# A change to a kernel

A Trainium2 kernel in raw Bass for eight cores. Each change is traced through the code before it is run; then its result is given, and at the end why.

## The inputs

From the reference program:

~~~python
kernel_name = 'mk_seq_postln_d1_jaxref_2048_ff2b0a'
def setup_inputs(seed: int = 0):
    np.random.seed(seed)
    _w = jnp.asarray
    def _L0_attn_setup():
        import jax, jax.numpy as jnp
        import numpy as np
        H = 16
        KVH = 4
        D = 128
        HID = 2048
        EPS = 1e-06
        GROUPS = H // KVH
        def elu_plus_one(x):
            return jax.nn.elu(x) + 1.0
        def _repeat_kv(x, b, s):
            x = x.reshape(b, s, KVH, 1, D)
            x = jnp.broadcast_to(x, (b, s, KVH, GROUPS, D))
            return x.reshape(b, s, H * D)
        def _split_heads(x, b, s, nh):
            return x.reshape(b, s, nh, D).transpose(0, 2, 1, 3)
        key = jax.random.key(seed)
        ks = jax.random.split(key, 8)
        s = 0.02
        return {'hidden_states': jax.random.normal(ks[0], (2, 4096, HID), jnp.float32), 'Wq': jax.random.normal(ks[1], (H * D, HID), jnp.float32) * s, 'bq': jnp.zeros((H * D,), jnp.float32), 'Wk': jax.random.normal(ks[2], (KVH * D, HID), jnp.float32) * s, 'bk': jnp.zeros((KVH * D,), jnp.float32), 'Wv': jax.random.normal(ks[3], (KVH * D, HID), jnp.float32) * s, 'bv': jnp.zeros((KVH * D,), jnp.float32), 'Wo': jax.random.normal(ks[4], (HID, H * D), jnp.float32) * s}
    _L0_attn_in = _L0_attn_setup()
    def _L0_ffn_setup():
        import jax, jax.numpy as jnp
        import numpy as np
        D_MODEL = 2048
        D_FF = 8192
        def absmean_quant(w):
            scale = jnp.mean(jnp.abs(w))
            mask = (jnp.abs(w) >= scale * 0.7).astype(w.dtype)
            return jnp.sign(w) * mask
        key = jax.random.key(seed)
        k_x, k_w1, k_w2 = jax.random.split(key, 3)
        x = jax.random.normal(k_x, (4, 4096, D_MODEL), dtype=jnp.float32)
        w1 = jax.random.normal(k_w1, (D_FF, D_MODEL), dtype=jnp.float32)
        b1 = jnp.zeros((D_FF,), dtype=jnp.float32)
        w2 = jax.random.normal(k_w2, (D_MODEL, D_FF), dtype=jnp.float32)
        b2 = jnp.zeros((D_MODEL,), dtype=jnp.float32)
        return {'x': x, 'w1': w1, 'b1': b1, 'w2': w2, 'b2': b2}
    _L0_ffn_in = _L0_ffn_setup()
    _d = {
        "L0_attn_hidden_states": _L0_attn_in["hidden_states"],
        "L0_attn_Wq": _L0_attn_in["Wq"],
        "L0_attn_bq": _L0_attn_in["bq"],
        "L0_attn_Wk": _L0_attn_in["Wk"],
        "L0_attn_bk": _L0_attn_in["bk"],
        "L0_attn_Wv": _L0_attn_in["Wv"],
        "L0_attn_bv": _L0_attn_in["bv"],
        "L0_attn_Wo": _L0_attn_in["Wo"],
        "L0_ffn_w1": _L0_ffn_in["w1"],
        "L0_ffn_b1": _L0_ffn_in["b1"],
        "L0_ffn_w2": _L0_ffn_in["w2"],
        "L0_ffn_b2": _L0_ffn_in["b2"],
    }
    _x0 = _d["L0_attn_hidden_states"]
    _d["L0_attn_hidden_states"] = jax.random.normal(jax.random.fold_in(jax.random.key(seed), 1), (4, 4096, 2048), dtype=_x0.dtype)
    del _x0
    return _d
~~~

## The kernel

This version passes the check below. Parts that the changes do not touch are left out, as marked.

~~~python
import contextlib
import numpy as np
import concourse.bass as bass
import concourse.mybir as mybir
from concourse.bass_utils import run_bass_kernel_spmd
F32 = mybir.dt.float32
BF16 = mybir.dt.bfloat16
# ... lines 8 to 13 stand in the diff
EPS_LN = 1e-5
CBAR = float(np.float32(0.7978845608))
K2048 = CBAR * 2048.0
C24 = float(2.0 ** -24)
# ... lines 18 to 20 left out
KB = 1024
# ... lines 22 to 60 left out
W1_PRE = 4
PRE_ITEM = [48, 52, 56, 60]
# ... lines 63 to 70 stand in the diff
    def din(name, shape):
        return nc.dram_tensor(name, shape, F32, kind="ExternalInput").ap()
# ... lines 73 to 85 left out
    out = nc.dram_tensor("out", [2048, 2048], F32, kind="ExternalOutput").ap()
    x1s = nc.dram_tensor("x1s", [16, 128, 2048], F32, kind="Internal").ap()
# ... lines 88 to 93 stand in the diff
    MA = nc.alloc_sbuf_tensor("MA", [128, 4096], F32)
    MB = nc.alloc_sbuf_tensor("MB", [128, 4096], F32)
    MC = nc.alloc_sbuf_tensor("MC", [128, 3072], F32)
    r1, r1f = R1.ap(), R1.bitcast(F32).ap()
    r3, r3f, r38 = R3.ap(), R3.bitcast(F32).ap(), R3.bitcast(FP8).ap()
    r18 = R1.bitcast(FP8).ap()
    rw, rwf, rw8 = RW.ap(), RW.bitcast(F32).ap(), RW.bitcast(FP8).ap()
    maf, mab = MA.ap(), MA.bitcast(BF16).ap()
    mbf, mbb, mb8 = MB.ap(), MB.bitcast(BF16).ap(), MB.bitcast(FP8).ap()
# ... lines 103 to 108 stand in the diff
    bq_sb = nc.alloc_sbuf_tensor("bq_sb", [128, 16], F32).ap()
    bq1_sb = nc.alloc_sbuf_tensor("bq1_sb", [128, 16], F32).ap()
    b1_sb = nc.alloc_sbuf_tensor("b1_sb", [128, 64], F32).ap()
    stats = nc.alloc_sbuf_tensor("stats", [128, 8 * 24], F32).ap()
    mv = nc.alloc_sbuf_tensor("mv", [128, 16], F32).ap()
    lnv = nc.alloc_sbuf_tensor("lnv", [128, 8], F32).ap()
    rstd = nc.alloc_sbuf_tensor("rstd", [128, 8], F32).ap()
    thr = nc.alloc_sbuf_tensor("thr", [128, 8], F32).ap()
# ... lines 117 to 122 stand in the diff
    def x_oth(blk, dc):
        return r3[:, blk * 8192 + dc * 512: blk * 8192 + (dc + 1) * 512]
    def x_own(t, dc):
        return r1[:, t * 8192 + dc * 512: t * 8192 + (dc + 1) * 512]
    def x_quarter(blk, q):
        base = r3 if blk < 4 else r1
# ... lines 129 to 134 left out
    def stage(j):
        return maf[:, j * 2048:(j + 1) * 2048] if j < 2 else mbf[:, 0:2048]
# ... lines 137 to 178 left out
    def wo_sb(ic, g):
        base, o = (rw, 0) if g < 2 else (r1, 0)
        o += ic * 1024 + (g % 2) * 512
        return base[:, o:o + 512]
    def wo_pair(half, pr):
        base, o = (rw, 0) if half == 0 else (r1, 0)
# ... lines 185 to 190 left out
    def w1q_sb(k):
        return mc8[:, (k % 4) * 2048:(k % 4 + 1) * 2048]
# ... lines 193 to 209 stand in the diff
    def b_raw(k, i):
        base, o = raw_at(k, i)
        return {"r3": r38, "mb": mb8, "r1": r18}[base][:, o:o + 2 * KB]
    def b_s1(k):
        return r38[:, (48 + 2 * k) * KB:(50 + 2 * k) * KB]
    def b_s6(k):
# ... lines 216 to 260 stand in the diff
        return zrow(tt)[:, g * 512:(g + 1) * 512]
    def st2(c, g):
# ... lines 263 to 281 left out
    def hb_half(P, half):
        base, o = (rw, 13312) if P == 0 else (r1, 30720)
# ... lines 284 to 290 left out
    def sems(name, n):
        return [sem(f"{name}{i}") for i in range(n)]
    d_bq, d_b1, d_bk, d_bv, d_b2 = [sem(n) for n in ("d_bq", "d_b1", "d_bk", "d_bv", "d_b2")]
    d_wk, d_wv, d_x0, d_xq = sems("d_wk", 4), sems("d_wv", 4), sems("d_x0_", 4), sems("d_xq", 4)
    d_x = sems("d_x", 8)
    d_st = sems("d_st", 3)
    d_h = sems("d_h", 3)
    d_wq = sems("d_wq", 3)
# ... lines 299 to 319 stand in the diff
    def n_m(u, i):
        return 7 * (u - NU_CL) + i
# ... lines 322 to 327 left out
    HF, H21, H12, H22 = range(1, 5)
    def n_h(u, i):
        return 4 * u + i
    def n_hs(j):
        return 16 * (j + 1)
# ... lines 333 to 345 left out
    def w_half(u):
        return w_tile(NW_FULL + u // 2)[:, (u % 2) * 1024:(u % 2 + 1) * 1024]
# ... lines 348 to 371 stand in the diff
    C_BASE = [sum(4 if m in CLASSICAL else 12 for m in range(n)) for n in range(NQ2 + 1)]
    T_BASE = [sum(n_prod(y // 4) for y in range(x)) for x in range(65)]
# ... lines 374 to 383 left out
    STRASSEN_X = [x for x in range(64) if x // 4 not in CLASSICAL]
    def n_as(x, i):
        return 4 * STRASSEN_X.index(x) + i
    def n_bz(n):
        return 4 * (n + 1)
# ... lines 389 to 406 stand in the diff
        e.dma_start(out=bvbc, in_=bv).then_inc(d_bv, 16)
        e.dma_start(out=bq_sb, in_=bq).then_inc(d_bq, 16)
# ... lines 409 to 411 left out
        def load_w(i):
            if W_PREV[i] >= 0:
                e.wait_ge(a_abs, W_PREV[i] + 1)
            e.dma_start(out=stage(w_slot(i)), in_=w_tile(i)).then_inc(d_st[w_slot(i)], 16)
# ... lines 416 to 445 left out
        def load_pre(r):
            if r == 0:
                e.wait_ge(a_abs, NW_ALL)
            elif r == 1:
                e.wait_ge(d_x1[2], 16 * 5)
            else:
                e.wait_ge(v_p2, r - 1)
# ... lines 453 to 493 stand in the diff
                    load_half(h + 3)
            if u == PRE_U0 - 1:
                load_pre(0)
                load_pre(1)
            if 1 <= u <= 59:
                load_w1(4 + u)
# ... lines 500 to 540 stand in the diff
            if q >= 1:
                e.dma_start(out=rw[:, q * 2048:(q + 1) * 2048], in_=wkh[q]).then_inc(d_wk[q], 16)
# ... lines 543 to 548 left out
        e.affine_select(ident, ident, pattern=[[-1, 128]], compare_op=ALU.is_equal, fill=0.0,
                        base=0, channel_multiplier=1).then_inc(p_id)
# ... lines 551 to 585 left out
        def sum_block(j, i):
            a11, a12 = w_half_block(2 * j, 0), w_half_block(2 * j, 1)
            a21, a22 = w_half_block(2 * j + 1, 0), w_half_block(2 * j + 1, 1)
            if i == Q5:
# ... lines 590 to 593 left out
                if j >= 4:
                    e.wait_ge(t_m, n_m(2 * (j - 2) + 1, M3))
                e.tensor_tensor(w_sum(j, 0), a11, a12, ALU.add, saturate=False).then_inc(p_q)
            else:
                if i == Q1:
                    if j < 3:
                        e.wait_ge(v_w1, 2 * j + 2)
                    else:
                        e.wait_ge(p_w1, n_w1(2 * j + 1))
                x, y, op, k = {Q1: (a11, a22, ALU.add, 1), Q6: (a21, a11, ALU.subtract, 2),
                               Q7: (a12, a22, ALU.subtract, 3), Q2: (a21, a22, ALU.add, 4)}[i]
# ... lines 605 to 619 stand in the diff
            j, P = u // 2, u % 2
            if j + 1 < 32:
                if j + 1 >= 3:
                    join_w1(2 * (j + 1) + P)
                for i in (Q5,) if P == 0 else (Q1, Q6, Q7, Q2):
                    sum_block(j + 1, i)
# ... lines 626 to 659 stand in the diff
            e.wait_ge(v_sv, sc + 1)
            for h in range(4):
# ... lines 662 to 854 left out
        def bank_free(n, i):
            m = P_BASE[n] + i
            if m >= 8:
                e.wait_ge(v_c, n_free(m - 8))
            elif m == 0:
                e.wait_ge(v_q, n_q(62, VC22))
            elif m == 1:
                e.wait_ge(a_c, n_c(63, C1))
                e.wait_ge(v_q, n_q(63, VF2))
            elif m == 2:
                e.wait_ge(a_c, n_c(63, C4))
            elif m == 3:
                e.wait_ge(a_c, n_c(63, C5))
            else:
# ... lines 869 to 889 stand in the diff
                for o in range(2):
                    i = 2 * tt + o
                    if s == 0:
                        bank_free(n, i)
                    for kk in range(2):
                        for fh in range(2):
                            for j in range(4):
                                b = kk * 2048 + fh * 1024 + j * 256 + tt * 128
                                ins = e.matmul(PB[z_bank(n, i)], a_raw(x)[:, b:b + 128],
                                               b_raw(2 * s + kk, 2 * o + fh)[:, j * 512:(j + 1) * 512],
                                               start=(s == 0 and kk + fh + j == 0),
                                               stop=(s == 3 and kk + fh + j == 5))
# ... lines 902 to 915 stand in the diff
                        e.wait_ge(v_as, n_as(x, a))
# ... lines 917 to 930 left out
                ins.then_inc(t_z)
# ... lines 932 to 937 left out
    def vector_program(e):
        e.wait_ge(d_wk[0], 16)
        e.tensor_copy(rw[:, 0:2048], stage(0)).then_inc(v_wk)
        e.wait_ge(v_wk, 1)
# ... lines 942 to 947 stand in the diff
        e.wait_ge(d_bk, 16)
# ... lines 949 to 955 stand in the diff
            e.wait_ge(t_k, sc + 1)
# ... lines 957 to 961 left out
        def make_sk(sc):
            e.wait_ge(v_kb, sc + 1)
            e.wait_ge(a_e, sc + 1)
# ... lines 965 to 1037 left out
        def ternary_w1(k):
# ... lines 1039 to 1044 left out
            e.wait_ge(v_b, k + 1)
            e.scalar_tensor_tensor(w1q_sb(k), stage(k % 2), thr[:, 1:2], b8t,
                                   ALU.is_ge, ALU.subtract, saturate=False).then_inc(v_w1)
        def mask_w1(k):
# ... lines 1049 to 1051 left out
            else:
                e.wait_ge(t_m, n_m(2 * (k // 2 - 2) + 1, M3))
            e.tensor_scalar(w1q_u(k), stage(k % 2), thr[:, 0:1], BITS_N, ALU.is_le, ALU.mult)
            if k == 6:
# ... lines 1056 to 1074 stand in the diff
            e.wait_ge(v_y, j + 1)
            e.bn_stats(st(c, g), yslot(c)[:, g * 512:(g + 1) * 512]).then_inc(v_bn)
            if j in ENDS:
                e.wait_ge(v_bn, j + 1)
                if c >= 2:
                    e.wait_ge(a_rs, c - 1)
                e.bn_aggr(mv[:, 2 * (c % 2):2 * (c % 2) + 2], st_all(c)).then_inc(v_ag)
        def finish_chunk(c):
            e.wait_ge(a_rs, c + 1)
            e.tensor_scalar(yslot(c), yslot(c), mv[:, 2 * (c % 2):2 * (c % 2) + 1],
                            rstd[:, c % 2:c % 2 + 1], ALU.subtract, ALU.mult).then_inc(v_x1)
# ... lines 1086 to 1133 left out
        for u in range(NU_CL, NU):
# ... lines 1135 to 1148 left out
            e.tensor_tensor(tq(u, 0), PB[m_bank(u, M6)], tq(u, 0), ALU.add).then_inc(v_q)
            e.wait_ge(t_m, n_m(u, M7))
            e.wait_ge(v_q, n_q(u, VF2))
            e.tensor_tensor(tq(u, 3), PB[m_bank(u, M7)], tq(u, 3), ALU.add).then_inc(v_q)
            e.wait_ge(t_m, n_m(u, M2))
            e.tensor_tensor(tq(u, 1), PB[m_bank(u, M2)], tq(u, 1), ALU.add).then_inc(v_q)
            e.wait_ge(v_q, n_q(u, VH1))
            e.tensor_tensor(tq(u, 0), tq(u, 0), PB[m_bank(u, M2)], ALU.subtract).then_inc(v_q)
            if u == THR2_QUAD - 1:
                begin_threshold(1)
            if 0 <= u - PRE_U0 < N_PRE:
                mask_w2(u - PRE_U0)
            if u == 63:
                mask_w2(26)
# ... lines 1163 to 1170 stand in the diff
                            ALU.add).then_inc(v_as)
# ... lines 1172 to 1189 stand in the diff
            e.bn_stats(st2(c, g), cslot(n, tt, o)).then_inc(v_bz)
        def post_classical(n):
            e.wait_ge(d_zp, n_zp(n))
            for i in range(4):
                e.wait_ge(t_z, T_BASE[4 * n + 3] + i + 1)
                c = cslot(n, i // 2, i % 2)
                e.tensor_tensor(c, PB[z_bank(n, i)], c, ALU.add).then_inc(v_c)
                if i >= 1:
                    stats_of(n, (i - 1) // 2, (i - 1) % 2, i)
                if n >= 8 and i == 3:
                    aggregate(n, 0)
            stats_of(n, 1, 1, 4)
            if n >= 8:
                aggregate(n, 1)
# ... lines 1204 to 1247 left out
        def normalise_z(n, tt):
            t = 2 * (n - 8) + tt
            e.wait_ge(v_lt, t + 1)
            e.wait_ge(a_rs2, t + 1)
            for o, m in ((0, 2048),) if t < 15 else ((0, 1024), (1024, 1024)):
                z = zrow(tt)[:, o:o + m]
                e.tensor_scalar(z, z, mv[:, 2 * tt:2 * tt + 1], rstd[:, tt:tt + 1],
                                ALU.subtract, ALU.mult).then_inc(v_ln)
        e.wait_ge(v_q, n_q(NU - 1, VC22))
        for x in range(64):
            n = x // 4
            if x + 1 in STRASSEN_X:
                a_sums(x + 1)
# ... lines 1261 to 1297 stand in the diff
        def abs_tile(i):
            j = w_slot(i)
            e.wait_ge(d_st[j], N_W[i])
            e.activation(stage(j), stage(j), AF.Abs, accum_out=wsum[:, i:i + 1]).then_inc(a_abs)
        def abs_half(u):
            e.wait_ge(d_h[u % 3], 16 * (u // 3 + 1))
            i = NW_FULL + u
            e.activation(stage_half(u), stage_half(u), AF.Abs, accum_out=wsum[:, i:i + 1]).then_inc(a_abs)
        e.wait_ge(v_init, 6)
# ... lines 1307 to 1336 left out
        def chunk_rstd(c):
# ... lines 1338 to 1342 left out
            e.activation(lnv[:, c % 2:c % 2 + 1], mv[:, 2 * (c % 2) + 1:2 * (c % 2) + 2], AF.Ln,
                         bias=c_eps_ln).then_inc(a_ls)
            e.wait_ge(a_ls, c + 1)
            e.activation(rstd[:, c % 2:c % 2 + 1], lnv[:, c % 2:c % 2 + 1], AF.Exp,
                         scale=-0.5).then_inc(a_rs)
# ... lines 1348 to 1367 left out
        def gelu(u, half, par, src):
# ... lines 1369 to 1373 left out
            e.activation(hb(P, half, par), src.rearrange("p (qd t) -> p qd t", qd=2), AF.Gelu,
                         bias=b1_sb[:, 2 * j + par:2 * j + par + 1]).then_inc(a_h)
# ... lines 1376 to 1385 left out
                abs_half(h)
        def neg_w2(r):
# ... lines 1388 to 1402 stand in the diff
                e.wait_ge(a_h, n_h(u - 2, H22))
            e.activation(tq(u, slot), PB[m_bank(u, i)], AF.Copy).then_inc(a_c)
        for u in range(NU_CL, NU):
            halves = list(w_behind_u(u))
            if u > NU_CL:
                e.wait_ge(v_q, n_q(u - 1, VC12))
# ... lines 1409 to 1430 left out
        e.wait_ge(v_q, n_q(NU - 1, VC12))
        gelu(NU - 1, 1, 0, tq(NU - 1, 2))
        e.wait_ge(v_q, n_q(NU - 1, VC22))
        gelu(NU - 1, 1, 1, tq(NU - 1, 0))
        store_hid(NU - 1, 1)
        def prefill(n):
            p, t = n // 8, n % 8
            if n == 0:
# ... lines 1439 to 1451 stand in the diff
                c = 2 * t + tt
                e.dma_start(out=zrow(tt)[:, p * 1024:(p + 1) * 1024],
                            in_=x1s[c, :, p * 1024:(p + 1) * 1024]).then_inc(d_zp, 16)
                if p == 1:
                    e.dma_start(out=zrow(tt)[:, 0:1024], in_=zs[c, :, 0:1024]).then_inc(d_zp, 16)
        def store_z(n):
            e.wait_ge(v_c, C_BASE[n + 1])
            for tt in range(2):
                e.dma_start(out=zs[2 * n + tt, :, 0:1024], in_=zrow(tt)[:, 0:1024]).then_inc(d_zs, 16)
        def rstd_z(t):
            tt = t % 2
            e.wait_ge(v_lt, t + 1)
            if t >= 2:
                e.wait_ge(v_ln, t - 1)
            else:
                e.wait_ge(v_x1, NCH)
            e.activation(lnv[:, tt:tt + 1], mv[:, 2 * tt + 1:2 * tt + 2], AF.Ln, bias=c_eps_ln).then_inc(a_ls2)
            e.wait_ge(a_ls2, t + 1)
            e.activation(rstd[:, tt:tt + 1], lnv[:, tt:tt + 1], AF.Exp, scale=-0.5).then_inc(a_rs2)
        def store_out(t):
            for o, m in ((0, 2048),) if t < 15 else ((0, 1024), (1024, 1024)):
# ... lines 1473 to 1486 stand in the diff
            rstd_z(2 * (n - 8) + 1)
            store_out(2 * (n - 8))
# ... lines 1489 to 1500 left out
def kernel(L0_attn_hidden_states, L0_attn_Wq, L0_attn_bq, L0_attn_Wk,
# ... lines 1502 to 1514 left out
    w2_h = contig(f32(L0_ffn_w2).T.reshape(16, 4, 128, 4, 512).transpose(3, 0, 2, 1, 4)
# ... lines 1516 to 1541 left out
~~~

## The check

Each version is built for the chip and then run in the instruction-level simulator with its race detector on. The run must end, and the outputs must be finite and agree with the reference within bounds. A version can fail by a data race, a semaphore race, a deadlock, NaN or inf, wrong values, a read of memory that it has not written, or a refusal by the build. The simulator fills memory that was never written with NaN and refuses most reads of bytes that still belong to an earlier tile.

## Change 1, to the kernel above

~~~diff
--- before.py
+++ after.py
@@ -8,6 +8,7 @@
 FP8 = mybir.dt.float8e4
 U8 = mybir.dt.uint8
 I32 = mybir.dt.int32
+U16 = mybir.dt.uint16
 AF = mybir.ActivationFunctionType
 ALU = mybir.AluOpType
 EPS_ATTN = 1e-6
@@ -63,8 +64,11 @@
 N_PRE = 26
 PRE_U0 = 38
 NQ2 = 16
-CLASSICAL = (0, 1, 8)
+CLASSICAL = (0, 1)
+X_CODE = 6
 BITS_P, BITS_N = 56.0, 184.0
+STEP = 16.0
+OFFSET = float(0x2020)
 def build_nc():
     nc = bass.Bass("TRN2", target_bir_lowering=False)
     es = contextlib.ExitStack()
@@ -88,6 +92,7 @@
     hd = nc.dram_tensor("hd", [8, 128, 64 * 256], BF16, kind="Internal").ap()
     zs = nc.dram_tensor("zs", [16, 128, 2048], F32, kind="Internal").ap()
     w2qd = nc.dram_tensor("w2qd", [64, 128, 2048], FP8, kind="Internal").ap()
+    w2sd = nc.dram_tensor("w2sd", [24, 128, 2048], FP8, kind="Internal").ap()
     R1 = nc.alloc_sbuf_tensor("R1", [128, 32768], BF16)
     R3 = nc.alloc_sbuf_tensor("R3", [128, 32768], BF16)
     RW = nc.alloc_sbuf_tensor("RW", [128, 16384], BF16)
@@ -103,6 +108,7 @@
     mcf, mcb, mc8 = MC.ap(), MC.bitcast(BF16).ap(), MC.bitcast(FP8).ap()
     r1u, r3u, rwu, mbu, mcu = [t.bitcast(U8).ap() for t in (R1, R3, RW, MB, MC)]
     r1i, r3i, rwi, mbi, mci = [t.bitcast(I32).ap() for t in (R1, R3, RW, MB, MC)]
+    r1h, mch = R1.bitcast(U16).ap(), MC.bitcast(U16).ap()
     ident = nc.alloc_sbuf_tensor("ident", [128, 128], BF16).ap()
     kvsb = nc.alloc_sbuf_tensor("kvsb", [128, 512], BF16).ap()
     ksrep = nc.alloc_sbuf_tensor("ksrep", [128, 512], BF16).ap()
@@ -117,6 +123,7 @@
     c_none = nc.alloc_sbuf_tensor("c_none", [128, 1], F32).ap()
     c_eps_at = nc.alloc_sbuf_tensor("c_eps_at", [128, 1], F32).ap()
     c_eps_ln = nc.alloc_sbuf_tensor("c_eps_ln", [128, 1], F32).ap()
+    c_pair = nc.alloc_sbuf_tensor("c_pair", [128, 1], F32).ap()
     PBt = [nc.alloc_psum_tensor(f"PB{i}", [128, 512], F32) for i in range(8)]
     PB = [t.ap() for t in PBt]
     PBb = [t.bitcast(BF16).ap() for t in PBt]
@@ -193,17 +200,15 @@
     def w2_tile(r):
         pair, k, i = r // 32, (r % 32) // 4, r % 4
         return w2h[2 * pair + i // 2, 2 * k + i % 2]
-    def pm_u(i):
-        return mbu[:, 8 * KB:10 * KB] if i % 2 == 0 else mcu[:, 8 * KB:10 * KB]
-    def pm_i(i):
-        return mbi[:, 2 * KB:2 * KB + 512] if i % 2 == 0 else mci[:, 2 * KB:2 * KB + 512]
+    pm1_u, pm1_i = mbu[:, 8 * KB:10 * KB], mbi[:, 2 * KB:2 * KB + 512]
+    pm2_u, pm2_i = mcu[:, 8 * KB:10 * KB], mci[:, 2 * KB:2 * KB + 512]
     def w1q_u(k):
         return mcu[:, (k % 4) * 2048:(k % 4 + 1) * 2048]
     def w1q_i(k):
         return mci[:, (k % 4) * 512:(k % 4 + 1) * 512]
     def raw_at(k, i):
         if k == 0:
-            return ("mb", (10 + 2 * i) * KB) if i < 3 else ("r1", 58 * KB)
+            return "mb", (8 + 2 * i) * KB
         if k == 2:
             return "mb", 2 * i * KB
         return "r3", (0, 16, 0, 24, 32, 40, 0, 8)[k] * KB + 2 * i * KB
@@ -216,45 +221,51 @@
         return rw8[:, 2 * k * KB:2 * (k + 1) * KB]
     def b_s7(k):
         return rw8[:, (16 + 2 * k) * KB:(18 + 2 * k) * KB]
-    def w2_ma(r):
-        return r - N_PRE if r < 28 else r - 27
     def w2_stage(r):
-        if r < N_PRE or r == 28:
-            return mbf[:, 0:2048] if r % 2 == 0 and r != 28 else r1f[:, 12288:14336]
-        j = w2_ma(r) % 2
-        return maf[:, j * 2048:(j + 1) * 2048]
-    def w2_dst_u(r):
         if r < N_PRE:
-            return rwu[:, 30 * KB:32 * KB] if r % 2 == 0 else r1u[:, 56 * KB:58 * KB]
+            return mbf[:, 0:2048] if r % 2 == 0 else r1f[:, 12288:14336]
+        return maf[:, (r % 2) * 2048:(r % 2 + 1) * 2048]
+    def w2_at(r):
+        if r < N_PRE:
+            return ("rw", 30 * KB) if r % 2 == 0 else ("r1", 56 * KB)
         if r < 32:
-            o = raw_at((r % 32) // 4, r % 4)[1]
-            return r3u[:, o:o + 2 * KB]
-        return mcu[:, (r % 4) * 2 * KB:(r % 4 + 1) * 2 * KB]
-    def w2_dst_i(r):
-        if r < N_PRE:
-            return rwi[:, 7680:8192] if r % 2 == 0 else r1i[:, 14336:14848]
-        if r < 32:
-            o = raw_at((r % 32) // 4, r % 4)[1] // 4
-            return r3i[:, o:o + 512]
-        return mci[:, (r % 4) * 512:(r % 4 + 1) * 512]
-    def w2_dst_8(r):
-        if r < N_PRE:
-            return rw8[:, 30 * KB:32 * KB] if r % 2 == 0 else r18[:, 56 * KB:58 * KB]
-        return mc8[:, (r % 4) * 2 * KB:(r % 4 + 1) * 2 * KB]
-    def a_slot(x):
-        return r1[:, (x % 3) * 7168:(x % 3 + 1) * 7168]
+            return "r3", raw_at(r // 4, r % 4)[1]
+        k, i = r // 4, r % 4
+        if k % 2 == 1:
+            return "mc", 2 * i * KB
+        return "r1", (48, 50, 56, 58)[i] * KB
+    def w2_u(r):
+        base, o = w2_at(r)
+        return {"rw": rwu, "r1": r1u, "r3": r3u, "mc": mcu}[base][:, o:o + 2 * KB]
+    def w2_i(r):
+        base, o = w2_at(r)
+        return {"rw": rwi, "r1": r1i, "r3": r3i, "mc": mci}[base][:, o // 4:o // 4 + 512]
+    def w2_8(r):
+        base, o = w2_at(r)
+        return {"rw": rw8, "r1": r18, "r3": r38, "mc": mc8}[base][:, o:o + 2 * KB]
+    def w2_h(r):
+        base, o = w2_at(r)
+        return {"r1": r1h, "mc": mch}[base][:, o // 2:o // 2 + 1024]
+    def dsum_u(j):
+        return r1u[:, (60 + 2 * j) * KB:(62 + 2 * j) * KB]
+    def dsum_i(j):
+        return r1i[:, (15 + j // 2) * KB + (j % 2) * 512:(15 + j // 2) * KB + (j % 2) * 512 + 512]
+    def dsum_8(j):
+        return r18[:, (60 + 2 * j) * KB:(62 + 2 * j) * KB]
     def a_raw(x):
-        return a_slot(x)[:, 0:4096]
+        return r1[:, (x % 4) * 4096:(x % 4 + 1) * 4096]
     def a_view(x):
         return a_raw(x).rearrange("p (kk fh j t) -> p kk fh j t", kk=2, fh=2, j=4)
     def a_part(x, fh, tt):
         return a_view(x)[:, :, fh, :, tt * 128:(tt + 1) * 128]
     def a_25(x):
-        return a_slot(x)[:, 4096:6144]
+        o = 16384 + (x % 2) * 3072
+        return r1[:, o:o + 2048]
     def a_1(x):
-        return a_slot(x)[:, 6144:7168]
+        o = 18432 + (x % 2) * 3072
+        return r1[:, o:o + 1024]
     def zrow(tt):
-        o = 10752 + tt * 2048
+        o = 11264 + tt * 2048
         return r1f[:, o:o + 2048]
     def cslot(n, tt, o):
         g = 2 * (n // 8) + o
@@ -299,21 +310,22 @@
     d_wo = sems("d_wo", 2)
     d_yi, d_y, d_x1 = sems("d_yi", 3), sems("d_y", 3), sems("d_x1_", 3)
     d_hs = sems("d_hs", 4)
-    d_ha = sems("d_ha", 3)
-    d_w2f, d_t2 = sems("d_w2f", 4), sems("d_t2_", 4)
-    d_br = sems("d_br", 4)
+    d_ha = sems("d_ha", 4)
+    d_w2f, d_t2 = sems("d_w2f", 4), sems("d_t2_", 2)
+    d_cs, d_ds = sems("d_cs", 8), sems("d_ds", 2)
+    d_br, d_bs = sems("d_br", 4), sems("d_bs", 4)
     d_zp, d_zs, d_out = sem("d_zp"), sem("d_zs"), sem("d_out")
     t_k, t_v, t_kv, t_q, t_n, t_qk, t_wo, t_tr, t_thr, t_cl, t_m, t_z = [
         sem(n) for n in ("t_k", "t_v", "t_kv", "t_q", "t_n", "t_qk", "t_wo", "t_tr", "t_thr",
                          "t_cl", "t_m", "t_z")]
     (v_init, v_kb, v_sk, v_sv, v_kvev, v_m, v_sq, v_at, v_y, v_bn, v_ag, v_x1, v_xb, v_thr,
-     v_b, v_w1, v_p2, v_c, v_bz, v_ln, v_lt, v_bs, v_q, v_wk, v_as, v_s) = [
+     v_b, v_w1, v_p2, v_c, v_bz, v_ln, v_lt, v_bs, v_q, v_wk, v_as, v_s, v_d) = [
         sem(n) for n in ("v_init", "v_kb", "v_sk", "v_sv", "v_kvev", "v_m", "v_sq", "v_at", "v_y",
                          "v_bn", "v_ag", "v_x1", "v_xb", "v_thr", "v_b", "v_w1", "v_p2", "v_c",
-                         "v_bz", "v_ln", "v_lt", "v_bs", "v_q", "v_wk", "v_as", "v_s")]
-    a_e, a_abs, a_eq, a_l, a_r, a_x1T, a_ls, a_rs, a_h, a_c, a_ls2, a_rs2, a_n1, a_n2 = [
+                         "v_bz", "v_ln", "v_lt", "v_bs", "v_q", "v_wk", "v_as", "v_s", "v_d")]
+    a_e, a_abs, a_eq, a_l, a_r, a_x1T, a_ls, a_rs, a_h, a_c, a_ls2, a_rs2, a_n1, a_n2, a_cv = [
         sem(n) for n in ("a_e", "a_abs", "a_eq", "a_l", "a_r", "a_x1T", "a_ls", "a_rs", "a_h",
-                         "a_c", "a_ls2", "a_rs2", "a_n1", "a_n2")]
+                         "a_c", "a_ls2", "a_rs2", "a_n1", "a_n2", "a_cv")]
     p_id, p_b2, p_bs, p_q, p_w1, p_w2, p_s = [
         sem(n) for n in ("p_id", "p_b2", "p_bs", "p_q", "p_w1", "p_w2", "p_s")]
     M1, M4, M5, M6, M7, M2, M3 = range(1, 8)
@@ -348,24 +360,13 @@
     def w1_load_no(k):
         return 16 * (N_ST[k % 2] + k // 2 + 1)
     def w2_signal(r):
-        if r == 28:
-            return d_w2f[1]
-        return d_w2f[r % 2] if r < N_PRE else d_w2f[2 + w2_ma(r) % 2]
+        return d_w2f[r % 2] if r < N_PRE else d_w2f[2 + r % 2]
     def w2_load_no(r):
-        if r == 28:
-            return 16 * (N_PRE // 2 + 1)
-        return 16 * ((r if r < N_PRE else w2_ma(r)) // 2 + 1)
+        return 16 * ((r if r < N_PRE else r - N_PRE) // 2 + 1)
     def n_w1(k):
         return k - 5
-    def n_n2(r):
-        return r + 1 if r < N_PRE else r - 31 + N_PRE
-    def t2_signal(r):
-        return d_t2[r % 2] if r < N_PRE else d_t2[r % 4]
     def n_t2(r):
-        if r < N_PRE:
-            return 16 * (r // 2 + 1)
-        return 16 * ((N_PRE // 2 if r % 4 < 2 else 0) + (r - 32) // 4 + 1)
-    T2_LAST = [n_t2(60 + j) for j in range(4)]
+        return 16 * (r // 2 + 1)
     def n_prod(n):
         return 4 if n in CLASSICAL else 7
     P_BASE = [sum(n_prod(m) for m in range(n)) for n in range(NQ2 + 1)]
@@ -389,18 +390,36 @@
     def n_zp(n):
         return 32 * (n + 1) if n < 8 else 256 + 64 * (n - 7)
     def n_br(pair, s):
-        return (48, 32, 16, 16)[s] * (pair + 1)
-    def n_s1(pair, k):
-        return 24 * pair + k + 1
-    def n_s34(pair, k, i):
-        return 24 * pair + 8 + 2 * k + i
-    def n_ps(pair, k, i):
-        return 16 * pair + 2 * k + i
+        return (48, 32, 16, 16)[s] + pair * (32, 32, 16, 16)[s]
+    def n_s1(k):
+        return 3 * k + 1
+    def n_s6(k):
+        return 3 * k + 2
+    def n_s7(k):
+        return 3 * k + 3
+    def n_s3(k):
+        return 24 + 2 * k + 1
+    def n_s4(k):
+        return 24 + 2 * k + 2
+    D6, D7, D1 = 1, 2, 3
+    def n_d(k, i):
+        return 3 * k + i
+    def n_d3(k):
+        return 2 * k + 1
+    def n_d4(k):
+        return 2 * k + 2
+    V6, V7, V3, V4, V1, V0R, V3R = range(1, 8)
+    def n_cv(k, i):
+        return 7 * k + i
+    def cs_signal(k, i):
+        return d_cs[(k % 2) * 4 + i]
+    def n_cs(k):
+        return 16 * (k // 2 + 1)
+    def step(x):
+        return divmod(x - X_CODE, 3)
     def p_tiles(x):
-        if not 8 <= x < 29 or x % 4 == 3:
-            return range(0)
-        a = 32 + 6 * (x // 4 - 2) + 2 * (x % 4)
-        return range(a, min(a + 2, 64))
+        k, ph = step(x)
+        return range(32 + 4 * k + 2 * ph, 34 + 4 * k + 2 * ph) if 0 <= k < 8 and ph < 2 else range(0)
     def sync_program(e):
         e.dma_start(out=stage(0), in_=wkh[0]).then_inc(d_wk[0], 16)
         e.dma_start(out=bk1bc, in_=bk).then_inc(d_bk, 16)
@@ -453,41 +472,53 @@
                 e.wait_ge(a_n2, r - 1)
             e.dma_start(out=w2_stage(r), in_=w2_tile(r)).then_inc(w2_signal(r), 16)
         def load_w2(r):
-            if r < 28:
+            if r < N_PRE + 2:
                 e.wait_ge(v_w1, 63 + r - N_PRE)
-            elif r == 28:
-                e.wait_ge(v_p2, N_PRE)
-                e.wait_ge(a_n2, N_PRE)
-            else:
-                e.wait_ge(v_p2, r - 2 if r < 31 else r - 1)
-                if r >= 34:
-                    e.wait_ge(a_n2, n_n2(r - 2))
+            else:
+                e.wait_ge(v_p2, r - 1)
+                e.wait_ge(a_n1, r - 1)
             e.dma_start(out=w2_stage(r), in_=w2_tile(r)).then_inc(w2_signal(r), 16)
         def load_raw(pair, a, b):
-            if pair == 0:
-                for j in range(2):
-                    e.wait_ge(d_t2[j], n_t2(b - 2 + j) if (b - 2) % 2 == j else n_t2(b - 1))
-            else:
-                for r in range(max(32, b - 4), b):
-                    e.wait_ge(t2_signal(r), n_t2(r))
             k, i = (a % 32) // 4, a % 4
             base, o = raw_at(k, i)
             n = (b - a) * 2 * KB
-            e.dma_start(out={"r3": r38, "mb": mb8, "r1": r18}[base][:, o:o + n].rearrange("p (r f) -> p r f", f=2048),
+            e.dma_start(out={"r3": r38, "mb": mb8}[base][:, o:o + n].rearrange("p (r f) -> p r f", f=2048),
                         in_=w2qd[a:b].rearrange("r p f -> p r f")).then_inc(d_br[(a % 32) // 8], 16)
+        def spilled(b):
+            for j in range(2):
+                e.wait_ge(d_t2[j], n_t2(b - 2 + j) if (b - 2) % 2 == j else n_t2(b - 1))
+        def load_sum(q, base, o, no):
+            a = 8 * no + 2 * q
+            e.dma_start(out=base[:, o:o + 4 * KB].rearrange("p (r f) -> p r f", f=2048),
+                        in_=w2sd[a:a + 2].rearrange("r p f -> p r f")).then_inc(d_bs[q], 16)
+        def load_group(q):
+            for k in (2 * q, 2 * q + 1):
+                for i in range(4):
+                    e.wait_ge(cs_signal(k, i), n_cs(k))
+            a = 32 + 8 * q
+            if q < 2:
+                load_raw(1, a, a + 4)
+                load_raw(1, a + 4, a + 8)
+            else:
+                load_raw(1, a, a + 8)
+            e.wait_ge(d_ds[0], 16 * (4 * q + 4))
+            e.wait_ge(d_ds[1], 16 * (2 * q + 2))
+            load_sum(q, r38, (48 + 4 * q) * KB, 0)
+            load_sum(q, rw8, (16 + 4 * q) * KB, 2)
+            load_sum(q, rw8, 4 * q * KB, 1)
         def load_a(x):
             n = x // 4
             if n < 4:
                 e.wait_ge(d_hs[n // 2], n_hs(8 * (x % 4) + 7))
             elif x % 4 == 0:
                 e.wait_ge(d_hs[(n % 8) // 2], n_hs(31))
-            if x < 2:
+            if x < 3:
                 e.wait_ge(t_m, n_m(62, M3))
-            elif x == 2:
+            elif x == 3:
                 e.wait_ge(t_m, n_m(63, M3))
             else:
-                e.wait_ge(t_z, T_BASE[x - 2])
-            e.dma_start(out=a_raw(x), in_=hd[n % 8, :, (x % 4) * 4096:(x % 4 + 1) * 4096]).then_inc(d_ha[x % 3], 16)
+                e.wait_ge(t_z, T_BASE[x - 3])
+            e.dma_start(out=a_raw(x), in_=hd[n % 8, :, (x % 4) * 4096:(x % 4 + 1) * 4096]).then_inc(d_ha[x % 4], 16)
         for u in range(NU):
             for h in w_behind_u(u - 1) if u >= 1 else ():
                 if h + 3 < NW_HALF:
@@ -500,41 +531,36 @@
             if 2 <= u + 2 - PRE_U0 < N_PRE:
                 load_pre(u + 2 - PRE_U0)
             if u == 50:
-                load_raw(0, 0, 3)
-                load_raw(0, 3, 4)
+                spilled(4)
+                load_raw(0, 1, 4)
             if u >= 62:
                 load_w2(N_PRE + u - 62)
         load_a(0)
+        e.wait_ge(p_w1, n_w1(63))
+        load_raw(0, 0, 1)
+        spilled(8)
         load_raw(0, 4, 8)
         load_a(1)
+        load_a(2)
+        load_w2(28)
         e.wait_ge(v_p2, N_PRE - 1)
-        e.wait_ge(a_n2, N_PRE - 1)
+        e.wait_ge(a_n1, N_PRE - 1)
         load_raw(0, 8, 12)
         load_raw(0, 12, 16)
+        e.wait_ge(t_m, n_m(63, M3))
+        load_raw(0, 16, 24)
+        load_w2(29)
+        load_a(3)
+        spilled(N_PRE)
         load_raw(0, 24, 26)
-        load_w2(28)
-        load_w2(29)
         load_w2(30)
-        load_a(2)
-        load_raw(0, 16, 24)
         load_w2(31)
-        load_a(3)
         for x in range(4, 64):
             load_a(x)
-            for r in p_tiles(x - 1):
+            for r in p_tiles(x):
                 load_w2(r)
-            if 30 <= x < 34:
-                q = x - 30
-                e.wait_ge(t_z, T_BASE[29 + q])
-                if q == 0:
-                    load_raw(1, 32, 35)
-                    load_raw(1, 35, 36)
-                    load_raw(1, 36, 40)
-                elif q == 1:
-                    load_raw(1, 40, 44)
-                    load_raw(1, 44, 48)
-                else:
-                    load_raw(1, 32 + 8 * q, 40 + 8 * q)
+            if 32 <= x < 36:
+                load_group(x - 32)
         e.wait_ge(d_out, 16 * 17)
     def gpsimd_program(e):
         for q in range(4):
@@ -605,15 +631,14 @@
                 e.tensor_tensor(w_sum(j, k), x, y, op, saturate=False).then_inc(p_q)
         def join_w1(k):
             e.wait_ge(v_w1, k + 1)
-            e.tensor_tensor(w1q_i(k), w1q_i(k), pm_i(0), ALU.add).then_inc(p_w1)
+            e.tensor_tensor(w1q_i(k), w1q_i(k), pm1_i, ALU.add).then_inc(p_w1)
         def join_w2(r):
             e.wait_ge(v_p2, r + 1)
-            if r < N_PRE or r >= 32:
-                e.wait_ge(a_n2, n_n2(r))
-            e.tensor_tensor(w2_dst_i(r), w2_dst_i(r), pm_i(1 if r < N_PRE else r), ALU.add).then_inc(p_w2)
+            e.wait_ge(a_n2, r + 1)
+            e.tensor_tensor(w2_i(r), w2_i(r), pm2_i, ALU.add).then_inc(p_w2)
         def store_w2(r):
             e.wait_ge(p_w2, r + 1)
-            e.dma_start(out=w2qd[r], in_=w2_dst_8(r)).then_inc(t2_signal(r), 16)
+            e.dma_start(out=w2qd[r], in_=w2_8(r)).then_inc(d_t2[r % 2], 16)
         for i in (Q5, Q1, Q6, Q7, Q2):
             sum_block(2, i)
         for u in range(NU_CL, NU):
@@ -626,34 +651,49 @@
             if 0 <= u - PRE_U0 < N_PRE:
                 join_w2(u - PRE_U0)
                 store_w2(u - PRE_U0)
-            if u == 63:
-                join_w2(26)
-                join_w2(27)
-        def sum_w2(pair, k):
-            if k % 2 == 0:
-                e.wait_ge(d_br[k // 2], n_br(pair, k // 2))
-            if k >= 6 and pair == 0:
-                e.wait_ge(p_w2, 4 * k + 4)
-            e.tensor_tensor(b_s6(k), b_raw(k, 0), b_raw(k, 2), ALU.add, saturate=False).then_inc(p_s)
-            if pair == 0 and k < 2:
-                join_w2(28 + 2 * k)
-            e.tensor_tensor(b_s7(k), b_raw(k, 1), b_raw(k, 3), ALU.add, saturate=False).then_inc(p_s)
-            if pair == 0 and k < 2:
-                join_w2(29 + 2 * k)
-        e.wait_ge(t_m, n_m(63, M3))
-        e.wait_ge(a_h, n_h(63, H22))
-        for h in range(2):
-            e.wait_ge(d_hs[h], n_hs(31))
-        for j in range(2):
-            e.wait_ge(d_t2[j], n_t2(N_PRE - 2 + j))
-        for k in range(8):
-            sum_w2(0, k)
-        for x in range(8, 29):
+        for r in range(N_PRE, 32):
+            join_w2(r)
+        def code_sum(k, i, a, b):
+            j = 1 if i == D7 else 0
+            r0 = 32 + 4 * k
+            if i == D1:
+                e.wait_ge(d_ds[0], 16 * (2 * k + 1))
+            elif i == D6:
+                e.wait_ge(p_w2, r0 + 4)
+                if k == 0:
+                    e.wait_ge(d_hs[2], n_hs(31))
+                    e.wait_ge(d_hs[3], n_hs(31))
+                else:
+                    e.wait_ge(d_ds[0], 16 * 2 * k)
+            elif k >= 1:
+                e.wait_ge(d_ds[1], 16 * k)
+            e.tensor_tensor(dsum_i(j), w2_i(r0 + a), w2_i(r0 + b), ALU.add).then_inc(p_s)
+        def store_sum(k, i, no):
+            e.wait_ge(a_cv, n_cv(k, i))
+            j = 1 if i == V7 else 0
+            e.dma_start(out=w2sd[8 * no + k], in_=dsum_8(j)).then_inc(d_ds[j], 16)
+        def store_block(k, i, cv):
+            e.wait_ge(a_cv, n_cv(k, cv))
+            r = 32 + 4 * k + i
+            e.dma_start(out=w2qd[r], in_=w2_8(r)).then_inc(cs_signal(k, i), 16)
+        for x in range(X_CODE, X_CODE + 27):
+            k, ph = step(x)
             for r in p_tiles(x):
                 join_w2(r)
-                store_w2(r)
-        for k in range(8):
-            sum_w2(1, k)
+            if ph == 0 and k >= 1:
+                store_sum(k - 1, V6, 1)
+                store_sum(k - 1, V7, 2)
+            if ph == 1 and k >= 1:
+                store_block(k - 1, 2, V3)
+                store_block(k - 1, 1, V4)
+                code_sum(k - 1, D1, 0, 3)
+            if ph == 2 and k >= 1:
+                store_sum(k - 1, V1, 0)
+                store_block(k - 1, 0, V0R)
+                store_block(k - 1, 3, V3R)
+            if ph == 2 and k < 8:
+                code_sum(k, D6, 0, 2)
+                code_sum(k, D7, 1, 3)
     def tensor_program(e):
         def kv_products(sc):
             e.wait_ge(v_sk, sc + 1)
@@ -869,21 +909,17 @@
                 e.wait_ge(v_q, n_q(63, (VH1, VF, VH2, VC22)[m - 4]))
         def b_ready(n, s, i):
             k = 2 * s + 1
-            pair = n // 8
-            if i < 2:
-                e.wait_ge(v_s, n_s34(pair, k, 2 - i))
-            elif i == 3:
-                e.wait_ge(v_s, n_s1(pair, k))
-            elif i == 4:
-                e.wait_ge(p_s, n_ps(pair, k, 2))
-            elif i == 6:
-                e.wait_ge(p_s, n_ps(pair, k, 1))
+            if n == 2 and i in (0, 1, 3, 4, 6):
+                e.wait_ge(v_s, {0: n_s4, 1: n_s3, 3: n_s1, 4: n_s7, 6: n_s6}[i](k))
+            if n == 8 and i == 0:
+                e.wait_ge(d_br[s], n_br(1, s))
+            if n == 8 and i == 3:
+                e.wait_ge(d_bs[s], 48)
         def classical(n, s):
             x = 4 * n + s
-            e.wait_ge(d_ha[x % 3], 16 * (x // 3 + 1))
-            pair = n // 8
-            if n in (0, 8):
-                e.wait_ge(d_br[s], n_br(pair, s))
+            e.wait_ge(d_ha[x % 4], 16 * (x // 4 + 1))
+            if n == 0:
+                e.wait_ge(d_br[s], n_br(0, s))
             if n == 0 and s == 3:
                 e.wait_ge(p_w2, 32)
             for tt in range(2):
@@ -902,14 +938,12 @@
                     ins.then_inc(t_z)
         def strassen(n, s):
             x = 4 * n + s
-            fresh = n in (2, 9)
             for i in range(7):
                 if s == 0:
                     bank_free(n, i)
-                if fresh:
-                    b_ready(n, s, i)
+                b_ready(n, s, i)
                 if i == 0:
-                    e.wait_ge(d_ha[x % 3], 16 * (x // 3 + 1))
+                    e.wait_ge(d_ha[x % 4], 16 * (x // 4 + 1))
                 else:
                     a = (0, 0, 1, 2, 4, 0, 0)[i]
                     if a:
@@ -942,6 +976,7 @@
         e.memset(c_none, -1.0).then_inc(v_init)
         e.memset(c_eps_at, EPS_ATTN).then_inc(v_init)
         e.memset(c_eps_ln, EPS_LN).then_inc(v_init)
+        e.memset(c_pair, -2.0).then_inc(v_init)
         e.memset(ones, 1.0).then_inc(v_init)
         for sc in (0, 1, 2, 3, 8, 9):
             e.memset(sv_sb(sc), 1.0).then_inc(v_init)
@@ -949,7 +984,7 @@
         e.tensor_scalar(bk1bc, bk1bc, 1.0, None, ALU.add).then_inc(v_init)
         e.wait_ge(d_bq, 16)
         e.tensor_scalar(bq1_sb, bq_sb, 1.0, None, ALU.add).then_inc(v_init)
-        e.wait_ge(v_init, 12)
+        e.wait_ge(v_init, 13)
         e.wait_ge(d_bv, 16)
         bv3 = bvbc.rearrange("p (h e) -> p h e", h=4)
         def add_bk(sc, bank):
@@ -1056,19 +1091,12 @@
                 e.wait_ge(v_w1, 6)
             else:
                 e.wait_ge(p_w1, n_w1(k - 1))
-            e.tensor_scalar(pm_u(0), stage(k % 2), thr[:, 1:2], BITS_P, ALU.is_ge, ALU.mult).then_inc(v_w1)
+            e.tensor_scalar(pm1_u, stage(k % 2), thr[:, 1:2], BITS_P, ALU.is_ge, ALU.mult).then_inc(v_w1)
         def mask_w2(r):
             e.wait_ge(w2_signal(r), w2_load_no(r))
-            if N_PRE <= r < 32:
-                e.wait_ge(t_m, n_m(62, M3))
-                e.tensor_scalar(w2_dst_u(r), w2_stage(r), thr[:, 2:3], BITS_N, ALU.is_le, ALU.mult)
-            if r == N_PRE:
-                e.wait_ge(p_w1, n_w1(63))
-            elif r > N_PRE + 1:
-                e.wait_ge(p_w2, r - 1)
-            elif r >= 1:
-                e.wait_ge(p_w2, min(r, N_PRE))
-            e.tensor_scalar(pm_u(1 if r < N_PRE else r), w2_stage(r), thr[:, 3:4], BITS_P,
+            if r >= 1:
+                e.wait_ge(p_w2, r)
+            e.tensor_scalar(pm2_u, w2_stage(r), thr[:, 3:4], BITS_P if r < 32 else STEP,
                             ALU.is_ge, ALU.mult).then_inc(v_p2)
         def bn_item(j):
             c, g = ITEMS[j]
@@ -1163,8 +1191,12 @@
                 mask_w2(27)
         sum_m3(NU - 1)
         def a_sums(x):
-            e.wait_ge(d_ha[x % 3], 16 * (x // 3 + 1))
+            e.wait_ge(d_ha[x % 4], 16 * (x // 4 + 1))
             v = a_view(x)
+            if x - 2 in STRASSEN_X:
+                e.wait_ge(t_z, T_BASE[x - 1])
+            elif x == STRASSEN_X[0]:
+                e.wait_ge(t_m, n_m(63, M3))
             e.tensor_tensor(a_25(x).rearrange("p (kk j t) -> p kk j t", kk=2, j=4), v[:, :, 0], v[:, :, 1],
                             ALU.add).then_inc(v_as)
             e.tensor_tensor(a_1(x).rearrange("p (kk j t) -> p kk j t", kk=2, j=4), a_part(x, 0, 0), a_part(x, 1, 1),
@@ -1172,18 +1204,35 @@
             e.wait_ge(v_as, n_as(x, 2))
             e.tensor_tensor(a_part(x, 0, 1), a_part(x, 0, 1), a_part(x, 0, 0), ALU.subtract).then_inc(v_as)
             e.tensor_tensor(a_part(x, 1, 0), a_part(x, 1, 0), a_part(x, 1, 1), ALU.subtract).then_inc(v_as)
-        def sum_s1(pair, k):
+        def sum_raw(k):
             if k % 2 == 0:
-                e.wait_ge(d_br[k // 2], n_br(pair, k // 2))
-            if k >= 6 and pair == 0:
+                e.wait_ge(d_br[k // 2], n_br(0, k // 2))
+            if k >= 6:
                 e.wait_ge(p_w2, 4 * k + 4)
+            if k == 0:
+                e.wait_ge(t_m, n_m(63, M3))
             e.tensor_tensor(b_s1(k), b_raw(k, 0), b_raw(k, 3), ALU.add, saturate=False).then_inc(v_s)
-        def sum_s34(pair, k):
+            if k == 0:
+                e.wait_ge(a_h, n_h(63, H22))
+                for h in range(2):
+                    e.wait_ge(d_hs[h], n_hs(31))
+            if k == 7:
+                e.wait_ge(d_t2[0], n_t2(N_PRE - 2))
+            e.tensor_tensor(b_s6(k), b_raw(k, 0), b_raw(k, 2), ALU.add, saturate=False).then_inc(v_s)
+            e.tensor_tensor(b_s7(k), b_raw(k, 1), b_raw(k, 3), ALU.add, saturate=False).then_inc(v_s)
+        def sum_in_place(k):
             if k % 2 == 0:
-                e.wait_ge(t_z, T_BASE[(5 if pair == 0 else 33) + k // 2])
-            e.wait_ge(p_s, n_ps(pair, k, 2))
+                e.wait_ge(t_z, T_BASE[5 + k // 2])
+            e.wait_ge(v_s, n_s7(7))
             e.tensor_tensor(b_raw(k, 2), b_raw(k, 2), b_raw(k, 3), ALU.subtract, saturate=False).then_inc(v_s)
             e.tensor_tensor(b_raw(k, 1), b_raw(k, 1), b_raw(k, 0), ALU.subtract, saturate=False).then_inc(v_s)
+        def code_differences(k):
+            r0 = 32 + 4 * k
+            e.wait_ge(p_s, n_d(k, D7))
+            e.scalar_tensor_tensor(w2_h(r0 + 2), w2_h(r0 + 2), OFFSET, w2_h(r0 + 3),
+                                   ALU.add, ALU.subtract).then_inc(v_d)
+            e.scalar_tensor_tensor(w2_h(r0 + 1), w2_h(r0 + 1), OFFSET, w2_h(r0),
+                                   ALU.add, ALU.subtract).then_inc(v_d)
         def stats_of(n, tt, o, done):
             c, g = 2 * (n % 8) + tt, 2 * (n // 8) + o
             e.wait_ge(v_c, n_c2(n, done))
@@ -1261,37 +1310,33 @@
             if x % 4 == 0 and n >= 9:
                 normalise_z(n - 1, 0)
                 normalise_z(n - 1, 1)
-            if x < 2:
-                for r in range(28 + 2 * x, 30 + 2 * x):
+            for k, a, b in ((0, 28, 30), (1, 30, 31), (2, 31, 32)) if x == 0 else ():
+                sum_raw(k)
+                for r in range(a, b):
                     mask_w2(r)
+            if 1 <= x < 3:
+                sum_raw(2 * x + 1)
+                if x == 1:
+                    sum_raw(4)
             if x == 3:
                 post_classical(0)
-            if 2 <= x < 6:
-                sum_s1(0, 2 * (x - 2))
-                sum_s1(0, 2 * (x - 2) + 1)
-            if 5 <= x < 7:
-                sum_s34(0, 2 * (x - 5))
-                sum_s34(0, 2 * (x - 5) + 1)
+                sum_raw(6)
+            if x == 4:
+                sum_raw(7)
+            if 5 <= x < 8:
+                sum_in_place(2 * (x - 5))
+                sum_in_place(2 * (x - 5) + 1)
             if x == 7:
                 post_classical(1)
-            if 7 <= x < 9:
-                sum_s34(0, 2 * (x - 5))
-                sum_s34(0, 2 * (x - 5) + 1)
+                sum_in_place(6)
+                sum_in_place(7)
             for r in p_tiles(x):
                 mask_w2(r)
-            if x >= 8 and x % 4 == 3 and n != 8:
+            k, ph = step(x)
+            if ph == 0 and 1 <= k <= 8:
+                code_differences(k - 1)
+            if x >= 8 and x % 4 == 3:
                 post_strassen(n)
-            if 29 <= x < 33:
-                sum_s1(1, 2 * (x - 29))
-                sum_s1(1, 2 * (x - 29) + 1)
-            if 33 <= x < 35:
-                sum_s34(1, 2 * (x - 33))
-                sum_s34(1, 2 * (x - 33) + 1)
-            if x == 35:
-                post_classical(8)
-            if 35 <= x < 37:
-                sum_s34(1, 2 * (x - 33))
-                sum_s34(1, 2 * (x - 33) + 1)
         normalise_z(15, 0)
         normalise_z(15, 1)
     def scalar_program(e):
@@ -1388,15 +1433,58 @@
             e.wait_ge(w2_signal(r), w2_load_no(r))
             if r == 0:
                 e.wait_ge(v_thr, N_THR[2])
-            if r < N_PRE:
-                if r >= 2:
-                    e.wait_ge(t2_signal(r), n_t2(r - 2))
-            elif r >= 36:
-                e.wait_ge(t2_signal(r), n_t2(r - 4))
-            e.activation(w2_dst_8(r), w2_stage(r), AF.Sign, bias=thr[:, 5:6], scale=-1.0,
+            if 2 <= r < N_PRE:
+                e.wait_ge(d_t2[r % 2], n_t2(r - 2))
+            if r == N_PRE:
+                e.wait_ge(t_m, n_m(62, M3))
+            e.activation(w2_8(r), w2_stage(r), AF.Sign, bias=thr[:, 5:6], scale=-1.0,
                          saturate=False).then_inc(a_n1)
-            e.wait_ge(a_n1, n_n2(r))
-            e.activation(w2_dst_u(r), w2_dst_8(r), AF.Relu, scale=BITS_N).then_inc(a_n2)
+            e.wait_ge(a_n1, r + 1)
+            e.activation(w2_u(r), w2_8(r), AF.Relu, scale=BITS_N).then_inc(a_n2)
+        def code_w2(r):
+            k, i = (r - 32) // 4, r % 4
+            e.wait_ge(w2_signal(r), w2_load_no(r))
+            if k >= 2:
+                e.wait_ge(cs_signal(k, i), n_cs(k - 2))
+            elif r == 32:
+                e.wait_ge(t_m, n_m(63, M3))
+                e.wait_ge(v_p2, 32)
+                e.wait_ge(d_t2[1], n_t2(N_PRE - 1))
+            e.activation(w2_8(r), w2_stage(r), AF.Sign, bias=thr[:, 3:4], saturate=False).then_inc(a_n1)
+            e.wait_ge(a_n1, r + 1)
+            e.activation(w2_u(r), w2_8(r), AF.Relu, scale=STEP).then_inc(a_n2)
+        def value_of_sum(k, i):
+            j = 1 if i == V7 else 0
+            e.wait_ge(p_s, n_d(k, {V6: D6, V7: D7, V1: D1}[i]))
+            e.activation(dsum_8(j), dsum_u(j), AF.Identity, bias=c_pair, scale=1.0 / STEP,
+                         saturate=False).then_inc(a_cv)
+        def value_of_difference(k, i):
+            r = 32 + 4 * k + i
+            e.wait_ge(v_d, n_d3(k) if i == 2 else n_d4(k))
+            e.activation(w2_8(r), w2_u(r), AF.Identity, bias=c_pair, scale=1.0 / STEP,
+                         saturate=False).then_inc(a_cv)
+        def value_of_block(k, i):
+            r = 32 + 4 * k + i
+            e.wait_ge(p_s, n_d(k, D1))
+            e.wait_ge(v_d, n_d4(k))
+            e.activation(w2_8(r), w2_u(r), AF.Identity, bias=c_none, scale=1.0 / STEP,
+                         saturate=False).then_inc(a_cv)
+        def codes(x):
+            k, ph = step(x)
+            for r in p_tiles(x):
+                code_w2(r)
+            if not 1 <= k <= 8:
+                return
+            if ph == 0:
+                value_of_sum(k - 1, V6)
+                value_of_sum(k - 1, V7)
+            elif ph == 1:
+                value_of_difference(k - 1, 2)
+                value_of_difference(k - 1, 1)
+            else:
+                value_of_sum(k - 1, V1)
+                value_of_block(k - 1, 0)
+                value_of_block(k - 1, 3)
         def copy_product(u, i, k, slot):
             e.wait_ge(t_m, n_m(u, i))
             if u >= NU_CL + 2:
@@ -1439,13 +1527,14 @@
                 for j in range(3):
                     e.wait_ge(d_x1[j], 16 * (6 if j == 0 else 5))
                 e.wait_ge(t_m, n_m(63, M3))
-                e.wait_ge(v_p2, 29)
-                e.wait_ge(a_n2, N_PRE)
-                for j in range(2):
-                    e.wait_ge(d_t2[j], n_t2(N_PRE - 2 + j))
+                e.wait_ge(v_p2, N_PRE)
+                e.wait_ge(a_n1, N_PRE)
             elif n <= 8:
                 e.wait_ge(d_zs, 32 * n)
                 e.wait_ge(v_bz, n_bz(n - 1))
+                if n == 8:
+                    for i in range(4):
+                        e.wait_ge(cs_signal(6, i), n_cs(6))
             else:
                 e.wait_ge(d_out, 32 * (n - 8))
             for tt in range(2):
@@ -1473,14 +1562,14 @@
                 e.wait_ge(v_ln, t + 1 + o // 1024)
                 e.dma_start(out=out[t * 128:(t + 1) * 128, o:o + m],
                             in_=zrow(t % 2)[:, o:o + m]).then_inc(d_out, 16)
+        for r in range(N_PRE, 32):
+            neg_w2(r)
         prefill(0)
         for n in range(8):
             for x in range(4 * n + 1, 4 * n + 4):
-                for r in p_tiles(x):
-                    neg_w2(r)
+                codes(x)
             store_z(n)
-            for r in p_tiles(4 * n + 4):
-                neg_w2(r)
+            codes(4 * n + 4)
             prefill(n + 1)
         for n in range(8, 16):
             rstd_z(2 * (n - 8))
~~~

### Trace

1. Hunks in order.
- Constants: `CLASSICAL` loses 8; `X_CODE`, `STEP`, `OFFSET`, `U16` are added.
- DRAM `w2sd`, u16 views of R1 and MC, and a [128,1] `c_pair` are added.
- `pm_u(i)`/`pm_i(i)` become fixed `pm1_*` (MB 8–10 KiB) and `pm2_*` (MC 8–10 KiB). `raw_at(0, i)` moves into MB.
- `w2_stage`, `w2_at`, `dsum_*`, `a_raw`, `a_25`, `a_1` and `zrow` are re-placed.
- Semaphores `d_ha` (4), `d_t2` (2), `d_cs`, `d_ds`, `d_bs`, `v_d`, `a_cv` and their count functions change.
- The sync queue reorders its loads and adds `load_group`.
- The Pool queue drops `sum_w2`, joins 26..31 after its u loop, and then forms code sums and stores.
- The tensor queue has new `b_ready` and `d_ha` waits.
- The vector queue changes `mask_w2`, `a_sums` and `sum_raw`, and adds code differences.
- The scalar queue extends `neg_w2`, adds the code path, and runs `neg_w2` for 26..31 after its u loop.

2. Placement in R1, in bytes. `a_raw` has four slots of 8 KiB, 0–32 KiB. `a_25`/`a_1` have two sets of 6 KiB starting at element 16384, 32–44 KiB. `zrow(0)` is 44–52 KiB and `zrow(1)` 52–60 KiB. Code tiles of even k sit at 48, 50, 56 and 58 KiB, and `dsum` at 60 and 62 KiB. Do the code tiles hit `zrow`? For n < 8, `prefill` fills `zrow(tt)[:, 0:1024]`, which is 44–48 and 52–56 KiB, so the halves are disjoint. At n = 8 the other halves are used, and `prefill` then waits on `cs_signal(6, i)`, the last even k. This closes. `dsum_i(1)` starts at 15*1024+512 ints = 62 KiB, equal to `dsum_8(1)`.

3. Code arithmetic. `code_w2` does Sign(x + thr3), then Relu times 16, so x > -thr gives 16. `mask_w2` adds 16 when x >= thr. Codes are therefore 0, 16 and 32, and value = code/16 - 1, matching `c_none`. Two codes summed stay at or below 64 per byte, so the int32 add carries nothing, and an all-int32 Pool add is exact by the Trainium skill's GPSIMD page. The difference adds 0x2020 first: each byte lies in 0..64 after the borrow-free subtraction, and values below 65536 are exact in fp32. /16 - 2 matches `c_pair = -2`. This closes.

4. `p_tiles`: x = 6 gives k = 0, ph = 0, tiles 32, 33; x = 7 gives 34, 35; x = 9 gives 36, 37; x = 28 gives 62, 63. All 32 tiles appear once. `v_init` gains one memset and the later wait goes from 12 to 13. This closes.

5. `mask_w2` now has one scratch, `pm2_u`, and one wait on `p_w2`:
`if r >= 1: e.wait_ge(p_w2, r)`.
At r = 1 it needs join 0, and at r = 25 it needs join 24. For r < 26 the masks sit at u = 38 + r on Vector, with Pool's `join_w2(u - PRE_U0)` in the same u. Since `pm2` is single, the wait is what keeps the previous mask from being overwritten. For ordinary r it is satisfiable as long as the scalar queue has run `neg_w2(r - 1)` by then.

6. The last trip, u = 63, on Vector. The printed order is `mask_w2(25)` (63 - 38 = 25), then `if u == 63:` `mask_w2(26)`, `mask_w2(27)`, and after the loop `sum_m3(NU - 1)`. `mask_w2(26)` waits `p_w2 >= 26`: join 25 is issued in Pool's u = 63 iteration, so this can be met. `mask_w2(27)` waits `p_w2 >= 27`, which is `join_w2(26)`. In the old code it waited only on `min(r, N_PRE)`, or 26, using the other scratch. Who performs join 26 now, and when?

7. Pool runs `for r in range(N_PRE, 32): join_w2(r)` after its u loop. `join_w2(26)` waits `v_p2 >= 27`, met by mask 26, and now unconditionally `a_n2 >= 27`. The old code waited on `a_n2` only for `r < N_PRE or r >= 32`, because Vector wrote that destination itself; that Vector write is removed. So join 26 depends on `neg_w2(26)` on the scalar queue.

8. Where does scalar issue `neg_w2(26)`? The diff places `for r in range(N_PRE, 32): neg_w2(r)` immediately before `prefill(0)`, after these lines:
`e.wait_ge(v_q, n_q(NU - 1, VC12))`, `gelu(NU - 1, 1, 0, tq(NU - 1, 2))`,
`e.wait_ge(v_q, n_q(NU - 1, VC22))`, `gelu(NU - 1, 1, 1, tq(NU - 1, 0))`, `store_hid(NU - 1, 1)`.
Could the left-out scalar loop lines issue r = 26 earlier? The old `n_n2(r)` is r + 1 for r < 26 and r - 31 + 26 for r >= 32, so r = 32 had count 27: no negative pass existed for 26..31. The added loop is what supplies them, and an extra one in the unchanged loop would spoil `a_n1 >= r + 1`.

9. Who raises `v_q` to VC12 and VC22 of unit 63? In the printed Vector body, `tq(u,0)` takes M6 and loses M2, `tq(u,3)` takes M7, and `tq(u,1)` takes M2. M3 is not among the printed body products. By Strassen's form, C12 is M5 + M3 and C22 takes M3 last; these are the slots 2 and 0 read by the two late gelus. The body of `sum_m3` is left out, but its name, its argument NU - 1, and the scalar loop's wait on `n_q(u - 1, VC12)` one unit late all fit. Vector's own later `e.wait_ge(v_q, n_q(NU - 1, VC22))` comes after `sum_m3(NU - 1)`. So the last two counts of unit 63 come from `sum_m3(63)`, which is after `mask_w2(27)` on Vector.

10. The ring: Vector at `mask_w2(27)` needs `p_w2 >= 27`; Pool at `join_w2(26)` needs `a_n2 >= 27`; scalar needs VC12 of unit 63 before reaching `neg_w2(26)`; VC12 needs `sum_m3(63)`, behind `mask_w2(27)` on Vector's in-order queue. Could anything else raise `p_w2` to 27? Only `join_w2` increments it, once per r, and 0..25 give 26. Could `a_n2` reach 27 another way? Only `neg_w2` and `code_w2` raise it, and `code_w2` comes later still on scalar. Nothing breaks the ring.

11. Remaining places, briefly. Sync's `load_w2(28)` waits `v_p2 >= 27` and `a_n1 >= 27`; the latter is also blocked, so sync stops too. Classical n = 0 on the tensor queue starves of `d_br`. `load_raw(0, 0, 1)` over `pm1` waits on `n_w1(63)`, so that reuse is guarded. The code pipeline from x = 6 on is never reached.

12. Weighing: arithmetic, placement and tile numbering hold where printed. The cycle of step 10 holds on every schedule, since each leg is an explicit wait or in-order issue, and it comes before any output is written. The only unseen part is the body of `sum_m3`, and its role is fixed by the waits around it. The forecast is that the four queues stop near the end of the first feed-forward product.

Verdict before the run: it deadlocks (chance of passing: 4 in 100).

### Result

The version deadlocked.

~~~text
DeadlockException: Deadlock detected!
simulate(): machine quiescent with 5 timeline(s) still parked — deadlock:
  Core 0: ACT waits for DVE, DVE waits for PL, PL waits for ACT.
  Core 0: ACT is stuck at I-8584 (EventSemaphore, just before kernel.py:1419): v_q (Sem218) is 478 and must be >= 479. DVE I-4732 (TensorTensor, kernel.py:1159) would add 1, but comes 3 instructions after I-4729, where DVE is stuck; 1 more instruction would add to it.
  Core 0: DVE is stuck at I-4729 (EventSemaphore, just before kernel.py:1099): p_w2 (Sem243) is 26 and must be >= 27. PL I-1645 (TensorTensor, kernel.py:638) would add 1, but comes 1 instruction after I-1644, where PL is stuck; 37 more instructions would add to it.
  Core 0: PL is stuck at I-1644 (EventSemaphore, just before kernel.py:638): a_n2 (Sem236) is 26 and must be >= 27. ACT I-8595 (Activation, kernel.py:1443) would add 1, but comes 11 instructions after I-8584, where ACT is stuck; 37 more instructions would add to it.
  Core 0: SP is stuck at I-646 (EventSemaphore, just before kernel.py:480): a_n1 (Sem235) is 26 and must be >= 27. ACT I-8593 (Activation, kernel.py:1440) would add 1, but comes 9 instructions after I-8584, where ACT is stuck; 37 more instructions would add to it.
  Core 0: PE is stuck at I-17613 (EventSemaphore, just before kernel.py:934): d_br1 (Sem174) is 0 and must be >= 32. SP I-650 (DMACopy, kernel.py:485) would add 16, but comes 4 instructions after I-646, where SP is stuck; 3 more instructions would add to it.
~~~

## Trying a fix

Steps 6 to 10 found this ring: DVE lacks p_w2 27 (has 26), PL lacks a_n2 27, ACT lacks v_q 479 (has 478); SP and PE starve behind it. `sum_m3(NU - 1)` must precede `mask_w2(27)`, which keeps the single `pm2` scratch guarded.

~~~diff
--- before.py
+++ after.py
@@ -1189,6 +1189,6 @@
             if u == 63:
                 mask_w2(26)
-                mask_w2(27)
         sum_m3(NU - 1)
+        mask_w2(27)
         def a_sums(x):
             e.wait_ge(d_ha[x % 4], 16 * (x // 4 + 1))
~~~

With `sum_m3(NU - 1)` first, v_q can reach both late counts, ACT runs `neg_w2(26)`, PL joins 26 and mask 27 follows; no count changes. `load_w2(28)` then finds a_n1 at 27, and masks 28 to 31 alternate with joins without a ring. The risk is the code pipeline from step 6 on, never executed so far. Its recounted semaphores (d_ds, d_bs, d_br, cs_signal) and its placement close on paper. Chance of passing: 84 in 100.

The patched version passed the check.

The pass confirms that the new order breaks the ring and that nothing it hid fails this check; the patched version was not run on a chip. The patch cures the fault and gives up only mask 27 running ahead of `sum_m3(NU - 1)`. The cause's "must precede" is too strong: a second scratch, or `neg_w2(26)` placed ahead of the late gelus, would also cut the ring on paper, both untested.

## Why change 1 failed

The rule is in-order issue: a wait blocks every increment behind it on its queue, so waits that lead back to an increment behind them on their own queue can never be met. It comes from the code and the message. Before the change, two scratches let mask 27 wait only for join 25, and join 26 had no `a_n2` wait, since Vector wrote that destination itself. The code's waits would hang a chip in the same way; no chip run is shown.

The trace in hindsight. Steps 5 to 10 decided it, above all step 10, and they hold. One count is false: step 12 forecasts that four queues stop, but the message lists five parked, as steps 10 and 11 together already imply. Step 12 also calls the body of `sum_m3` the only unseen part, but step 8 rests on left-out lines of the scalar loop too.

Step 9 rested on the left-out body of `sum_m3`, inferred from its name and the surrounding waits. The message bears it out: the missing `v_q` increment comes three instructions after Vector's stuck wait. Step 8 likewise inferred that the unseen scalar loop issues no `neg_w2(26)`; the next `a_n2` increment, 11 instructions after ACT's stuck wait, confirms it. Step 11's starving of SP and PE is confirmed as well. The placement and code arithmetic of steps 2 to 4 are settled only so far as the patched version passed the simulator.

To carry over. When a double scratch becomes single and work moves to another engine's queue, follow each tightened wait at the last loop trip to its incrementing instruction, and check that no wait ahead of it on that queue needs, directly or through further queues, something issued behind the waiting instruction.
